# A change to a kernel

A Trainium2 kernel in raw Bass. Each change is traced through the code before it is run; then its result is given, and at the end why.

## The inputs

From the reference program:

~~~python
kernel_name = 'mk_cond_resid_d2_seqx_r4_969e3c'
~~~

The reference program's inputs, by name, type and shape:

~~~text
x: float32 [2, 1024, 256]
fside_Bx8_0: float32 [2, 8]
condB_sharedgateprob: float32 [2]
itok_B_0_2: int32 [2]
L0_cond_Wg: float32 [8, 256, 1024]
L0_cond_Wu: float32 [8, 256, 1024]
L0_cond_Wd: float32 [8, 1024, 256]
L0_cond_Sg: float32 [256, 1024]
L0_cond_Su: float32 [256, 1024]
L0_cond_Sd: float32 [1024, 256]
L1_cond_W1: float32 [256, 64]
L1_cond_b1: float32 [64]
L1_cond_v: float32 [64]
~~~

## The kernel

This version passes the check below. Parts that the changes do not touch are left out, as marked.

~~~python
from contextlib import ExitStack
from math import prod
import concourse.bass as bass
from concourse import mybir
F32 = mybir.dt.float32
F32R = mybir.dt.float32r
I32 = mybir.dt.int32
ALU = mybir.AluOpType
ACT = mybir.ActivationFunctionType
AX_X = mybir.AxisListType.X
P = 128
BANK = 512
# ... lines 13 to 16 left out
def cond_resid_kernel(nc, x, fside, shared_gate, prompt_type, Wg, Wu, Wd, Sg, Su, Sd, W1, b1, v, out):
    B, S, D = x.shape
    E, _, F = Wg.shape
    A = W1.shape[1]
    KD = D // P
    NT = S // BANK
# ... lines 23 to 25 left out
    PAIR = 2
    LAG = 2
    HB = LAG + 1
    WR = 3
# ... lines 30 to 35 stand in the diff
    XA = D + 2
    LANES = (0, 32, 64, 96)
    LANE = 32
    uses = [(e, f) for e in range(NEXP) for f in range(FT)]
    NU = len(uses)
    groups = [(b, n, n == 0, n == NU - 1) for b in range(B) for n in range(NU)]
    NG = len(groups)
    first_of_b = [b * NU for b in range(B)]
# ... lines 44 to 49 stand in the diff
    with ExitStack() as ctx:
        base = (nc.sbuf_base + 511) // 512 * 512
        cursor = [base]
        def place(name, shape, dt, offset):
            return nc.alloc_sbuf_tensor_at(name, shape, dt, offset=offset)
        def sb(name, shape, dt=F32):
            offset = cursor[0]
            cursor[0] += (prod(shape[1:]) * 4 + 31) // 32 * 32
            return place(name, shape, dt, offset)
# ... lines 59 to 62 left out
        def sem(name):
            return ctx.enter_context(nc.semaphore(name))
        xT = sb("xT", [P, B, KD, S])
# ... lines 66 to 72 left out
        s_tmp = [place(f"s_tmp{n}", [P, BANK], F32, l1_at[n // 2] + (2 * NP + n % 2) * BANK * 4) for n in range(4)]
        work_at = cursor[0]
        cursor[0] += 27 * BANK * 4
        wd = sb("wd", [P, DR, 2, DN, P], F32R)
        wq_at = cursor[0]
        wq = sb("wq", [P, WR, 2, NP, P], F32R)
        x_nat = place("x_nat", [P, B, NJ, D], F32, l1_at[1])
        silu0 = sb("silu0", [P, 2, BANK])
        silu1 = sb("silu1", [P, BANK])
        p7_sb = sb("p7_sb", [P, BANK])
        v_part = sb("v_part", [P, BANK])
        gate1 = sb("gate1", [P, BANK])
# ... lines 85 to 91 stand in the diff
        for t in range(NT):
            at = work_at + (13 + 2 * t * HB) * BANK * 4
            h_hi.append(place(f"h_hi{t}", [P, HB, BANK], F32R, at))
            h_lo.append(place(f"h_lo{t}", [P, HB, BANK], F32R, at + HB * BANK * 4))
        def piece(name, n, dt=F32):
            return place(name, [P, BANK], dt, work_at + n * BANK * 4)
# ... lines 98 to 101 left out
        LIES = {"a11": [(5, 6)], "s3": [(7, 8)], "s2": [(14, 17)],
                "a22": [(9, 10), (15, 18)], "a12": [(13, 16), (21, 24)],
                "s1": [(19, 22), (11, 12)], "s4": [(20, 23), (25, 26)]}
        c_hi = {q: [piece(f"{q}_hi{j}", n[0], F32R) for j, n in enumerate(LIES[q])] for q in LIES}
        c_lo = {q: [piece(f"{q}_lo{j}", n[1], F32R) for j, n in enumerate(LIES[q])] for q in LIES}
# ... lines 107 to 120 left out
        assert NT * A == P
        W1_sb = sb("W1_sb", [P, KD, 3 * A])
# ... lines 123 to 125 left out
        zero = sb("zero", [P, 1])
        warm = sb("warm", [P, 1])
        ident = sb("ident", [P, P])
        before = sb("before", [P, P])
        after = sb("after", [P, P])
# ... lines 131 to 162 left out
        for b in range(B):
            at = l1_at[b]
# ... lines 165 to 167 left out
            carry_r.append(place(f"carry_r{b}", [P, S], F32R, at))
            at += S * 4
            e_diag.append(place(f"e_diag{b}", [P, NJ, P], F32, at))
            at += S * 4
            attnT.append(place(f"attnT{b}", [P, BANK], F32, at))
            at += BANK * 4
            carry.append(place(f"carry{b}", [P, S], F32, at))
            at += S * 4
            for name, where in (("row", row), ("row_self", row_self), ("row_before", row_before),
                                ("row_after", row_after), ("neg", neg)):
                where.append(place(f"{name}{b}", [P, P], F32, at))
                at += P * 4
            neg_r.append(place(f"neg_r{b}", [2 * LANE, P], F32R, at))
            at += P * 4
            x1.append(place(f"x1_{b}", [P, NJ, XA], F32, at))
            assert at + NJ * XA * 4 <= l1_at[b] + 5 * S * 4 + (NJ * XA * 4 + 511) // 512 * 512 + S * 4
        pick = place("pick", [2 * LANE, NJ, P], F32R, wq_at)
        x2 = place("x2", [P, B, NJ, D], F32, wq_at + NJ * P * 4)
        assert (B * D + P) * NJ * 4 <= WR * 2 * NP * P * 4
        wq_kept = nc.dram_tensor("wq_kept", [NU, P, 2, NP, P], F32, kind="Internal").ap()
        wd_kept = nc.dram_tensor("wd_kept", [NU // PAIR, P, 2, DN, P], F32, kind="Internal").ap()
        acc_of = [banks(f"acc_of{t}", KD) for t in range(NT)]
        acc = [[acc_of[t][:, d, :] for t in range(NT)] for d in range(KD)]
# ... lines 191 to 201 left out
        const_step = sem("const_step")
# ... lines 203 to 208 left out
        xs_hi_done = [sem(f"xs_hi_done{b}") for b in range(B)]
        xs_split = [sem(f"xs_split{b}") for b in range(B)]
        staged_g = [sem(f"staged_g{s}") for s in range(RAWS)]
# ... lines 212 to 218 stand in the diff
        wd_fetched = [sem(f"wd_fetched{s}") for s in range(DR)]
        t_step = sem("t_step")
        gu0_hi_done = sem("gu0_hi_done")
# ... lines 222 to 226 left out
        d_hi_done = sem("d_hi_done")
        d_split = sem("d_split")
        td_step = sem("td_step")
        td_hi_done = sem("td_hi_done")
        td_split = sem("td_split")
# ... lines 232 to 242 left out
        down_done = [sem(f"down_done{t}") for t in range(NT)]
        acc_read = [sem(f"acc_read{t}") for t in range(NT)]
        sum_made = {q: sem(f"{q}_made") for q in ("s1", "s2", "s3", "s4")}
# ... lines 246 to 292 left out
        dve_steps(0, *FINISHED[0])
        dve_steps(1, "parg0", "parg1")
        for names in FINISHED[1:]:
# ... lines 296 to 302 stand in the diff
        COL = e_ps[:, 0:NJ]
        ROW = [ps[:, 0:P] for ps in (g_ps, acc[0][NT - 1])]
        BLK = [ps[:, 0:NJ] for ps in (e_ps, acc[1][NT - 1])]
        MAXB = [[e_ps, e_ps], [acc[d][NT - 1] for d in range(KD)]]
# ... lines 307 to 311 left out
        def down_weights(i, d):
            k, at = i // PAIR % DR, i % PAIR * KD + d
            return wd[:, k, 0, at], wd[:, k, 1, at]
        ABOUT = {"a11": 0, "a12": 2, "s4": 3, "s1": 4, "s3": 5, "s2": 6, "a22": 7}
        P_BANK = {"a11": acc[0][0][:], "s3": acc[1][0][:], "s2": acc[0][1][:]}
        TURN = acc[1][1][:]
        TURNS = ("a22", "a12", "s1", "s4")
# ... lines 319 to 324 left out
        def into(q, b):
            d, t = {"a12": (0, 0), "s4": (1, 0), "a22": (0, 1), "s1": (1, 1)}[q]
# ... lines 327 to 329 left out
        CONST_STEPS = 1 + 2 * NT + 2 + 4 + 2 + 1 + 3 + 1 + 1 + 1 + 1 + 6 + 3 + 3 + B * (2 + 4 + 6 + 3)
# ... lines 331 to 346 left out
        def load_w(queue, m, w, tiles, rows, sem):
            e, f = uses[m * PAIR]
            n = len(tiles)
            s, at, cols = m % RAWS, tiles[0] * P, slice((f + tiles[0]) * P, (f + tiles[0] + n) * P)
            queue.dma_start(raw[:, s, rows, at:at + n * P],
                            w[e % E][:, cols].rearrange("(k p) f -> p k f", p=P)).then_inc(sem, 16)
        def load_gu(queue, m):
            g, u = (Wg, Wu) if uses[m * PAIR][0] < E else ([Sg], [Su])
            load_w(queue, m, g, range(PAIR), slice(1, 3), staged_g[m % RAWS])
            load_w(queue, m, u, range(PAIR), slice(0, 4, 3), staged_u[m % RAWS])
# ... lines 357 to 364 stand in the diff
        def _(sp):
            for i in range(0, NJ // PIECE, NT):
                load_x(sp, 0, i)
            load_x(sp, 0, NJ // PIECE - 1)
            load_w(sp, 0, Wg, (1,), slice(1, 3), staged_g[0])
            load_w(sp, 0, Wu, (1,), slice(0, 4, 3), staged_u[0])
            for i in range(NJ // PIECE):
                sp.wait_ge(x_loaded[0][i], 16)
            load_gu(sp, 1)
            sp.dma_start(probs[:], fside.unsqueeze(0).broadcast_to([P, B, E])).then_inc(gates_loaded, 16)
            sp.dma_start(sg[:], shared_gate.unsqueeze(0).broadcast_to([P, B])).then_inc(gates_loaded, 16)
            load_d(sp, 0)
            for i in range(NJ // PIECE):
                load_x(sp, 1, i)
            load_d(sp, 1)
            sp.dma_start(ptype_i[:], prompt_type.unsqueeze(0).broadcast_to([P, B])).then_inc(l1_loaded, 16)
            sp.dma_start(W1_sb[:, :, A:2 * A], W1.rearrange("(k p) a -> p k a", p=P)).then_inc(l1_loaded, 16)
# ... lines 382 to 399 stand in the diff
                    sp.wait_ge(wd_stored[k % DR], (SP0 - 1 - k % DR) // DR * 16 + 16)
                    sp.wait_ge(down_done[1], (k - DR + 1) * PAIR)
                else:
                    q = "s4" if (p - DR) % 2 else "a12"
                    sp.wait_ge(c_used[q], p - DR + 1)
# ... lines 405 to 410 stand in the diff
                if n % PAIR == 0 and n:
                    fetch_d(n // PAIR - 1)
            fetch_d(SPS)
            for b in range(B):
                for i in range(NJ // PIECE):
                    sp.wait_ge(out_done, b * NJ + (i + 1) * PIECE)
                    sp.dma_start(out_dram[b, i], x2[:, b, i * PIECE:(i + 1) * PIECE, :]).then_inc(stored, 16)
            sp.wait_ge(stored, 16 * B * NJ // PIECE)
        @block.gpsimd
        def _(pool):
            steps = [0]
            t_steps = [0]
            def const(ins):
                steps[0] += 1
                ins.then_inc(const_step, 1)
                pool.wait_ge(const_step, steps[0])
# ... lines 427 to 430 left out
            nc.gpsimd.memset(zero[:], 0.0).then_inc(ones_ready, 1)
# ... lines 432 to 435 left out
            def split(src, hi, lo, n, hi_done, hi_count, lo_done):
                nc.gpsimd.tensor_tensor(hi, src, zero[:, 0:1].unsqueeze(2).broadcast_to([P, n, P]),
                                        ALU.add).then_inc(hi_done, 1)
                pool.wait_ge(hi_done, hi_count)
                nc.gpsimd.tensor_tensor(lo, src, hi.bitcast(F32), ALU.subtract).then_inc(lo_done, 1)
            def combine(s, cols):
                w = raw[:, s, :, cols]
                n = cols.stop - cols.start
                t_made(nc.gpsimd.tensor_tensor(w[:, 4:6, :], w[:, 1:4:2, :],
                                               w[:, 0:1, :].broadcast_to([P, 2, n]), ALU.subtract))
# ... lines 446 to 478 stand in the diff
                    pool.wait_ge(staged_g[s], (m // RAWS + 1) * 16)
                    pool.wait_ge(staged_u[s], (m // RAWS + 1) * 16)
                    combine(s, slice(0, PAIR * P))
                    return
                hi, lo = weights(0)
                w = raw[:, s, :, 0:P]
                pool.wait_ge(first_g, 16)
                split(w[:, 1:3, :], hi[:, 0:2, :], lo[:, 0:2, :], 2, gu0_hi_done, 1, gu0_split)
                pool.wait_ge(first_u, 16)
                combine(s, slice(0, P))
                split(w[:, 3:8, :], hi[:, 2:NP, :], lo[:, 2:NP, :], NP - 2, gu_hi_done, 1, gu_split)
# ... lines 490 to 496 stand in the diff
                const(nc.gpsimd.iota(lane_i[:], pattern=[[0, 1]], base=0, channel_multiplier=1))
# ... lines 498 to 508 stand in the diff
                const(nc.gpsimd.memset(score_col[:], 0.0))
                for side in range(NT):
                    const(nc.gpsimd.memset(W1_sb[:, :, 2 * side * A:(2 * side + 1) * A], 0.0))
                    const(nc.gpsimd.memset(v_sb[(1 - side) * A:(2 - side) * A, side:side + 1], 0.0))
                const(nc.gpsimd.iota(pos_i[:], pattern=[[P, NJ]], base=0, channel_multiplier=1))
                const(nc.gpsimd.tensor_copy(pos[:], pos_i[:]))
            def flags():
                pool.wait_ge(l1_loaded, (2 + 2 * NT) * 16)
                const(nc.gpsimd.tensor_copy(ptype[:], ptype_i[:]))
                const(nc.gpsimd.tensor_scalar(is_pre[:], ptype[:], 0.0, None, ALU.is_equal))
                const(nc.gpsimd.tensor_scalar(is_post[:], ptype[:], 1.0, None, ALU.is_equal))
# ... lines 520 to 531 stand in the diff
                const(nc.gpsimd.tensor_scalar(mask[:, b, :], ident[:], w_self[:, one], None, ALU.mult))
# ... lines 533 to 542 stand in the diff
                pool.wait_ge(gates_loaded, 2 * 16)
                nc.gpsimd.tensor_scalar(sg_rest[:], sg[:], -1.0, 1.0, ALU.mult, ALU.add).then_inc(gate_step, 1)
                nc.gpsimd.tensor_copy(gates[:, :, E:NEXP], sg[:].unsqueeze(2)).then_inc(gate_step, 1)
# ... lines 546 to 571 stand in the diff
                nc.gpsimd.tensor_tensor(carry_r[b][rows, half], carry[b][rows, half],
                                        carry_r[b][rows, half].bitcast(F32), ALU.subtract).then_inc(carry_done, 1)
            def sums_h(p):
# ... lines 575 to 577 left out
                if p:
                    pool.wait_ge(c_split["s2"], p)
                    pool.wait_ge(sum_made["s4"], p)
                nc.gpsimd.tensor_tensor(s3[:], a_own[:], a21[p % 2][:], ALU.subtract).then_inc(sum_made["s3"], 1)
                pool.wait_ge(sum_made["s3"], p + 1)
                pool.wait_ge(h_done[1], i + 2)
                nc.gpsimd.tensor_tensor(a21[p % 2][:], a21[p % 2][:], a_own[:], ALU.add).then_inc(sum_made["s1"], 1)
                pool.wait_ge(c_split["s3"], p + 1)
                nc.gpsimd.tensor_tensor(s3[:], a_own[:], s3[:], ALU.subtract).then_inc(sum_made["s2"], 1)
                pool.wait_ge(sum_made["s2"], p + 1)
                pool.wait_ge(h_done[0], i + 2)
                pool.wait_ge(c_split["a12"], p + 1)
                nc.gpsimd.tensor_tensor(a12[:], a12[:], s3[:], ALU.subtract).then_inc(sum_made["s4"], 1)
            def join():
                joins = [0]
                def joined_to(d, t, src):
                    dst = xT[:, 1, d, t * BANK:(t + 1) * BANK]
                    joins[0] += 1
                    nc.gpsimd.tensor_tensor(dst, dst, src, ALU.add).then_inc(joined, 1)
# ... lines 597 to 604 left out
            for b in range(B):
                pool.wait_ge(p_done[3], end_of_b[b] + 1)
                nc.gpsimd.memset(x1[b][:, :, D:XA], 1.0).then_inc(x1_ones, 1)
                nc.gpsimd.memset(e_diag[b][:].bitcast(F32), 0.0).then_inc(diag_zeroed, 1)
# ... lines 609 to 614 stand in the diff
            pool.wait_ge(diag_zeroed, B)
            rows = slice(0, 2 * LANE)
            nc.gpsimd.tensor_tensor(pick[:], blk_same[rows, :].unsqueeze(2).broadcast_to([2 * LANE, NJ, P]),
                                    zero[rows, 0:1].unsqueeze(2).broadcast_to([2 * LANE, NJ, P]),
                                    ALU.add).then_inc(pick_made, 1)
# ... lines 620 to 626 left out
        def _(act):
            load_x(act, 0, 1)
            load_w(act, 0, Wg, (0,), slice(1, 3), first_g)
            load_w(act, 0, Wu, (0,), slice(0, 4, 3), first_u)
            act.wait_ge(ones_ready, 2)
            nc.scalar.activation(warm[:], zero[:], ACT.Silu).then_inc(warm_done, 1)
            def copy_xT(b, *blocks):
                for t, k in blocks:
                    act.wait_ge(xT_done, (b * NT + t) * KD + k + 1)
                    nc.scalar.activation(xT[:, b, k, t * BANK:(t + 1) * BANK], acc[k][t][:],
                                         ACT.Copy).then_inc(xT_copied, 1)
            def round_x(b, q):
                if q in SQ:
                    act.wait_ge(s_done[b], SQ[q] + 1)
                elif b == 0:
                    act.wait_ge(xT_done, BLOCK[q][0] * KD + BLOCK[q][1] + 1)
                nc.scalar.activation(xs_hi[b][:, XQ[q], :], x_source(b, q), ACT.Copy).then_inc(xs_hi_done[b], 1)
            def round_w(n):
                act.wait_ge(t_step, 3 * (n // PAIR + 2 if n >= PAIR else n + 1))
                if n >= WR:
                    act.wait_ge(p_done[3], n - WR + 1)
                    act.wait_ge(wq_stored[n % WR], n // WR * 16)
                s, j = n // PAIR % RAWS, n % PAIR
# ... lines 650 to 655 stand in the diff
                    act.wait_ge(h_done[0], i - 1)
                elif i >= 2:
                    act.wait_ge(h_split[0], i - 1)
                elif i == 1:
                    act.wait_ge(xs_split[0], XQ[5] + 1)
                nc.scalar.activation(v_ps[i % 2][:], g_ps[:], ACT.Copy).then_inc(seeded, 1)
# ... lines 662 to 666 left out
            def keep_p7(i):
# ... lines 668 to 670 left out
                nc.scalar.activation(p7_sb[:], e_ps[:], ACT.Copy).then_inc(p7_copied, 1)
            def keep_v(i):
# ... lines 673 to 675 left out
                nc.scalar.activation(v_part[:], v_ps[i % 2][:], ACT.Copy).then_inc(v_copied, 1)
# ... lines 677 to 681 left out
            def round_h(t, i):
                act.wait_ge(h_done[t], i + 1)
                if i >= HB:
                    act.wait_ge(down_done[t], i - HB + 1)
                nc.scalar.activation(h_hi[t][:, i % HB, :], h_of(t, i), ACT.Copy).then_inc(h_hi_done[t], 1)
            def round_c(q, p):
                hi = home(q, p)[0]
# ... lines 689 to 691 left out
                elif q == "s2" or (q, p) == ("a22", 1):
                    act.wait_ge(down_done[1], NU - 1)
                elif (q, p) == ("a12", 1):
                    act.wait_ge(down_done[1], NU)
                elif q in ("a12", "s1", "s4"):
                    act.wait_ge(down_done[1], NU if (q, p) in (("s1", 0), ("s4", 0)) else NU - 2)
# ... lines 698 to 710 left out
                else:
                    act.wait_ge(sum_made[q], p + 1)
                    src = {"s1": a21[p % 2], "s2": s3, "s3": s3, "s4": a12}[q]
                nc.scalar.activation(hi, src[:], ACT.Copy).then_inc(c_hi_done[q], 1)
# ... lines 715 to 717 left out
            def copy_col(b):
                act.wait_ge(col_done, b + 1)
                n = len(LANES)
                nc.scalar.activation(score_col[:, b, 0:n * LANE].rearrange("p (n j) -> p n j", j=LANE)[:, :, 0:NJ],
                                     COL.unsqueeze(1).broadcast_to([P, n, NJ]), ACT.Copy).then_inc(col_ready, 1)
            def copy_row(b):
                act.wait_ge(row_done, b + 1)
                nc.scalar.activation(row[b][:], ROW[b], ACT.Copy).then_inc(row_copied, 1)
                nc.scalar.activation(row_self[b][:], ROW[b], ACT.Identity,
                                     bias=f_self[:, b:b + 1]).then_inc(row_copied, 1)
            def copy_max(n):
                act.wait_ge(max_done, n + 1)
                nc.scalar.activation(carry[0][:, n * BANK:(n + 1) * BANK], MAXB[0][n][:],
                                     ACT.Copy).then_inc(max_copied, 1)
            def copy_x1(b, *banks):
                for n in banks:
                    act.wait_ge(x1_done, b * NB + n + 1)
                    nc.scalar.activation(x1[b][:, n * JB:(n + 1) * JB, 0:D],
                                         X1[b][n][:].rearrange("p (j d) -> p j d", d=D),
                                         ACT.Copy).then_inc(x1_copied, 1)
# ... lines 738 to 740 left out
            def copy_sum(b):
                act.wait_ge(sum_done, b + 1)
                nc.scalar.activation(blk_sum[:, b, :], SUM[b], ACT.Copy).then_inc(sum_rounded, 1)
            def exp_carry(b, blocks):
                act.wait_ge(dve_l1, DVE_L1["bias", b])
                for j in blocks:
                    n, at = j * P // BANK, slice(j * P % BANK, j * P % BANK + P)
# ... lines 748 to 755 left out
            def round_carry(b, n):
# ... lines 757 to 759 left out
                nc.scalar.activation(carry_r[b][:, half], carry[b][:, half], ACT.Copy).then_inc(carry_rounded, 1)
# ... lines 761 to 793 left out
            nc.scalar.activation(weights(1)[0][:, 0:2, :], raw[:, 0, 1:3, P:PAIR * P], ACT.Copy).then_inc(gu1_hi_done, 1)
# ... lines 795 to 803 left out
            for i in range(NU):
# ... lines 805 to 808 left out
                elif i == 2:
# ... lines 810 to 813 left out
                elif i == 1:
# ... lines 815 to 821 left out
                if i == 1:
                    copy_xT(1, (1, 0))
                if i in round_at and i:
# ... lines 825 to 830 stand in the diff
                    round_c("s2", p - 1)
                seed(i + 1)
                gate_second(i)
                first_bank(L1_STEP.get(i))
                if p:
                    round_c("s4", p - 1)
# ... lines 837 to 843 left out
            def odd(i, p):
# ... lines 845 to 849 left out
                if p == SPS:
                    act.wait_ge(c_used["a11"], SPS)
                    nc.scalar.activation(res[:], P_BANK["a11"], ACT.Copy).then_inc(p1_kept, 1)
# ... lines 853 to 886 left out
        def _(dve):
# ... lines 888 to 908 left out
            def rest_x(b, q):
# ... lines 910 to 912 left out
                nc.vector.tensor_tensor(xs_lo[b][:, XQ[q], :], x_source(b, q),
                                        xs_hi[b][:, XQ[q], :].bitcast(F32), ALU.subtract).then_inc(xs_split[b], 1)
            def rest_w(n):
# ... lines 916 to 918 left out
                hi, lo = weights(n)
                s, j = n // PAIR % RAWS, n % PAIR
                part = slice(2 if n == 1 else 0, NP)
                nc.vector.tensor_tensor(lo[:, part, :], raw[:, s, 1 + part.start:8, j * P:(j + 1) * P],
                                        hi[:, part, :].bitcast(F32), ALU.subtract).then_inc(gu_split, 1)
            rest_x(0, 1)
            rest_x(0, 2)
            dve.wait_ge(xT_done, KD + 1)
# ... lines 927 to 939 left out
            nc.vector.tensor_tensor(weights(1)[1][:, 0:2, :], raw[:, 0, 1:3, P:PAIR * P],
                                    weights(1)[0][:, 0:2, :].bitcast(F32), ALU.subtract).then_inc(gu1_split, 1)
# ... lines 942 to 948 left out
            def second_gate(i):
# ... lines 950 to 953 left out
                nc.vector.tensor_tensor(gate1[:], e_ps[:], v_part[:], ALU.add).then_inc(gate1_done, 1)
            def second_up(i):
                dve.wait_ge(p_done[5], i + 1)
                dve.wait_ge(p7_copied, i + 1)
                nc.vector.tensor_tensor(up1[:], v_ps[i % 2][:], p7_sb[:], ALU.add).then_inc(up1_done, 1)
            def hidden_second(i):
                dve.wait_ge(silu1_done, i + 1)
                dve.wait_ge(up1_done, i + 1)
                if i >= NU:
                    r, p = i - NU, (i - NU) // PAIR
                    if i == NU:
                        dve.wait_ge(gu_split, NU)
                        dve.wait_ge(d_split, NU)
                        dve.wait_ge(td_split, NU // PAIR)
# ... lines 968 to 971 left out
                    else:
                        dst = a_own
                        dve.wait_ge(c_split["a11"], p + 1)
                        if p < SPS:
                            dve.wait_ge(sum_made["s3"], p + 1)
# ... lines 977 to 984 left out
            def hidden_first(i):
# ... lines 986 to 989 left out
                else:
                    r, p = i - NU, (i - NU) // PAIR
                    if r % PAIR == 0:
                        dst = a_own[:]
                        if p:
                            dve.wait_ge(c_split["a22"], p)
                            dve.wait_ge(sum_made["s2"], p)
                    else:
                        dst = a12[:]
                        if p:
                            dve.wait_ge(c_split["s4"], p)
                nc.vector.scalar_tensor_tensor(out=dst, in0=silu0[:, i % 2, :], scalar=gate_of(i),
                                               in1=v_ps[i % 2][:], op0=ALU.mult, op1=ALU.mult).then_inc(h_done[0], 1)
            def rest_c(q, p):
                src = {"a11": a_own, "a22": a_own, "a12": a12, "s1": a21[p % 2], "s2": s3,
                       "s3": a21[p % 2] if p == SPS else s3, "s4": a12}[q]
                hi, lo = home(q, p)
                dve.wait_ge(c_hi_done[q], p + 1)
                nc.vector.tensor_tensor(lo, src[:], hi.bitcast(F32), ALU.subtract).then_inc(c_split[q], 1)
            def empty(i):
# ... lines 1010 to 1016 left out
                nc.vector.tensor_tensor(dst, TURN, dst, ALU.add).then_inc(emptied, 1)
            def rest_h(t, i):
                dve.wait_ge(h_hi_done[t], i + 1)
                nc.vector.tensor_tensor(h_lo[t][:, i % HB, :], h_of(t, i), h_hi[t][:, i % HB, :].bitcast(F32),
                                        ALU.subtract).then_inc(h_split[t], 1)
            def add_acc(t, i):
                b = groups[i][0]
                half = slice(t * BANK, (t + 1) * BANK)
                dve.wait_ge(down_done[t], NU + (PAIR if b else 0))
# ... lines 1026 to 1028 left out
                for d in range(KD):
                    nc.vector.tensor_tensor(xT[:, b, d, half], acc[d][t][:], xT[:, b, d, half],
                                            ALU.add).then_inc(acc_read[t], 1)
# ... lines 1032 to 1047 left out
                step_done("before", b, nc.vector.tensor_tensor_scan(
                    row_before[b][:, 1:P], row[b][:, 0:P - 1], row[b][:, 0:P - 1], NEG_INF, ALU.max, ALU.max))
                step_done("after", b, nc.vector.tensor_tensor_scan(
                    row_after[b][:, P - 2::-1], row[b][:, P - 1:0:-1], row[b][:, P - 1:0:-1], NEG_INF,
                    ALU.max, ALU.max))
# ... lines 1053 to 1109 left out
            def rest_sum(b):
                rows = slice(LANES[1], LANES[1] + LANE)
                dve.wait_ge(sum_rounded, b + 1)
                nc.vector.tensor_tensor(blk_sum[rows, b, :], SUM[b][rows, :], blk_sum[rows, b, :].bitcast(F32),
                                        ALU.subtract).then_inc(sum_copied, 1)
            def finish(b, blocks):
                for j in blocks[::HEAD]:
# ... lines 1117 to 1124 left out
                    for i in range(HEAD):
                        nc.vector.scalar_tensor_tensor(out=x2[:, b, j + i, :], in0=pair[:, i, 0:D],
                                                       scalar=rden[:, b, j + i:j + i + 1], in1=x1[b][:, j + i, 0:D],
                                                       op0=ALU.mult, op1=ALU.add).then_inc(out_done, 1)
            def second_layer(k):
                if k == 1:
                    dve.wait_ge(const_step, CONST_STEPS)
                    block_maxima(0)
                elif k == 2:
                    maxima_beside(0)
                elif k == 3:
                    max_joins(0)
                elif k == 4:
                    negative_maxima(0)
                elif k in (5, 6):
                    spread_out(0, k - 5)
            def second_layer_bank(k):
                if k == 3:
                    carried_maxima(0)
                elif k in (6, 7):
                    prob_args(0, k - 6)
            for i in range(NU):
# ... lines 1147 to 1149 left out
                elif i >= NT and i - 1 in round_at:
# ... lines 1151 to 1160 left out
                if i == 2:
                    dve.wait_ge(xT_copied, len(BLOCK) + KD * NT)
                for q in COMBINE_X1.get(i, ()):
                    combine_x(1, q)
                for q in REST_X1.get(i, ()):
# ... lines 1166 to 1172 stand in the diff
                hidden_second(i)
                second_layer_bank(L1_STEP.get(i))
                if p == 0:
                    c12, c22 = into("s4", 1), into("s1", 1)
                    nc.vector.tensor_tensor(c12, c12, c22, ALU.subtract).then_inc(x_less, 1)
# ... lines 1178 to 1181 left out
                if p:
                    rest_c("s4", p - 1)
# ... lines 1184 to 1187 left out
            def odd(i, p):
# ... lines 1189 to 1192 left out
                if p == 0:
                    add_acc(0, end_of_b[0])
                if p < SPS:
                    rest_c("s3", p)
                else:
                    dve.wait_ge(p1_kept, 1)
                    c11 = xT[:, 1, 0, 0:BANK]
                    nc.vector.tensor_tensor(c11, P_BANK["a11"], c11, ALU.add).then_inc(res_step, 1)
                    dve.wait_ge(c_used["s2"], SPS)
                    nc.vector.tensor_tensor(res[:], P_BANK["s2"], res[:], ALU.add).then_inc(res_step, 1)
                hidden_first(i)
                if p == SPS:
                    dve.wait_ge(joined, NT)
                    dve.wait_ge(res_step, 2)
                    nc.vector.tensor_tensor(res[:], P_BANK["s3"], res[:], ALU.add).then_inc(res_step, 1)
# ... lines 1208 to 1231 left out
        def _(pe):
# ... lines 1233 to 1249 left out
            def product(q, i, ps, start):
# ... lines 1251 to 1253 left out
                hi, lo = weights(i)
# ... lines 1255 to 1292 left out
            def down(t, i):
                b, n, first, end = groups[i]
                pe.wait_ge(d_split, n + 1)
                if first:
                    pe.wait_ge(xT_copied, len(BLOCK) + KD * (t + 1))
# ... lines 1298 to 1301 left out
                mm.then_inc(down_done[t], 1)
            def down_sum(q, p, ps, start, stop):
                k = SP0 + p
                pe.wait_ge(wd_fetched[k % DR], (p // DR + 1) * 16)
# ... lines 1306 to 1308 left out
            def own_sum(q, p):
                if p == 0:
                    pe.wait_ge(acc_read[1 if q == "s2" else 0], KD)
                down_sum(q, p, P_BANK[q], p == 0, p == SPS - 1)
            def turn_sum(i):
                q, pairs = turn_of(i)
                if i == FIRST_TURN:
                    pe.wait_ge(acc_read[1], KD)
# ... lines 1317 to 1320 left out
            def last_pair():
                k, done = SP0 + SPS, {}
                pe.wait_ge(wd_fetched[k % DR], (SPS // DR + 1) * 16)
                for f in range(PAIR):
                    for t in range(NT):
# ... lines 1326 to 1336 left out
                        mm.then_inc(down_done[t], 1)
            def attn(b):
                for t in range(NT):
                    pe.wait_ge(acc_read[t], KD * (b + 1))
# ... lines 1341 to 1423 left out
            def first_bank(k):
                if k is not None and k != 5:
                    pe.wait_ge(gate1_done, L1_AT + L1_EVERY * k + 1)
# ... lines 1427 to 1438 left out
            def second_bank(k):
                if k in (1, 2, 3):
                    pe.wait_ge(silu0_done, L1_AT + L1_EVERY * k + 2)
# ... lines 1442 to 1458 left out
            for i in range(NG):
                if i == L1_AT:
                    pe.wait_ge(const_step, CONST_STEPS)
# ... lines 1462 to 1531 left out
~~~

## The check

Each version is built for the chip and then run in the instruction-level simulator with its race detector on. The run must end, and the outputs must be finite and agree with the reference within bounds. A version can fail by a data race, a semaphore race, a deadlock, NaN or inf, wrong values, a read of memory that it has not written, or a refusal by the build. The simulator fills memory that was never written with NaN and refuses most reads of bytes that still belong to an earlier tile. The race detector takes semaphore waits and drains, with what follows from them, as order. Queue order serves between TensorE's matmuls and transposes, except in the row-tile case below; on another engine it does not order a compute instruction's write after an earlier compute instruction's read, whatever the distance. It also counts as data races, when nothing orders them, two engines on one PSUM bank and 32-partition quadrant, reads included; two matmuls from different row tiles of one tiling mode into one bank and quadrant; and two Pool instructions in which different Q7 cores both read or both write the same 16 partitions, the cores being counted from each operand's start partition. A wait on an engine's compute instruction covers its earlier compute instructions. Most reads of SBUF or PSUM bytes last written under another tensor's name are refused, padding included.

## Change 1, to the kernel above

~~~diff
--- before.py
+++ after.py
@@ -30,6 +30,7 @@
     DR = 3
     DN = 8
     RAWS = 2
+    RAWD = 3
     JB = BANK // D
     NB = NJ // JB
     PIECE = 2
@@ -44,6 +45,7 @@
     end_of_b = [(b + 1) * NU - 1 for b in range(B)]
     SP0 = NU // PAIR
     SPS = NU // PAIR - 1
+    KEEP = 3
     round_at = {n - WR: n for n in range(WR, NU)}
     x_dram = x.rearrange("b (h j p) d -> b h p j d", p=P, j=PIECE)
     out_dram = out.rearrange("b (h j p) d -> b h p j d", p=P, j=PIECE)
@@ -85,7 +87,7 @@
         up1 = sb("up1", [P, BANK])
         res = sb("res", [P, BANK])
         raw = place("raw", [P, RAWS, 8, PAIR * P], F32, work_at)
-        raw_d = place("raw_d", [P, RAWS, DN, P], F32, work_at + 8 * BANK * 4)
+        raw_d = [place(f"raw_d{n}", [P, DN, P], F32, work_at + at * BANK * 4) for n, at in enumerate((8, 10, 25))]
         blank = place("blank", [P, BANK], F32R, work_at + 12 * BANK * 4)
         h1 = place("h1", [P, BANK], F32, work_at + 12 * BANK * 4)
         h_hi, h_lo = [], []
@@ -212,7 +214,7 @@
         staged_u = [sem(f"staged_u{s}") for s in range(RAWS)]
         first_g = sem("first_g")
         first_u = sem("first_u")
-        staged_d = [sem(f"staged_d{s}") for s in range(RAWS)]
+        staged_d = [sem(f"staged_d{s}") for s in range(RAWD)]
         wq_stored = [sem(f"wq_stored{s}") for s in range(WR)]
         wd_stored = [sem(f"wd_stored{s}") for s in range(DR)]
         wq_fetched = [sem(f"wq_fetched{s}") for s in range(WR)]
@@ -296,7 +298,8 @@
             dve_steps(0, *names)
         for names in FINISHED:
             dve_steps(1, *names)
-        L1_AT = end_of_b[0] + LAG + 1
+        ADD_AT = end_of_b[0] + LAG + 1
+        L1_AT = NU + 32
         L1_EVERY = 2
         L1_STEP = {L1_AT + L1_EVERY * k: k for k in range(8)}
         X1 = [[e_ps, g_ps, g_ps, e_ps], [g_ps, v_ps[1], g_ps, e_ps]]
@@ -357,8 +360,8 @@
         def load_d(queue, m):
             e, f = uses[m * PAIR]
             d = Wd[e] if e < E else Sd
-            queue.dma_start(raw_d[:, m % RAWS, 0:PAIR * KD, :].rearrange("p (j k) d -> p j (k d)", k=KD),
-                            d[f * P:(f + PAIR) * P, :].rearrange("(j p) d -> p j d", p=P)).then_inc(staged_d[m % RAWS], 16)
+            queue.dma_start(raw_d[m % RAWD][:, 0:PAIR * KD, :].rearrange("p (j k) d -> p j (k d)", k=KD),
+                            d[f * P:(f + PAIR) * P, :].rearrange("(j p) d -> p j d", p=P)).then_inc(staged_d[m % RAWD], 16)
         def load_x(queue, b, i):
             queue.dma_start(x_nat[:, b, i * PIECE:(i + 1) * PIECE, :], x_dram[b, i]).then_inc(x_loaded[b][i], 16)
         @block.sync
@@ -382,18 +385,21 @@
             for t in range(NT):
                 sp.dma_start(b1_sb[t * A:(t + 1) * A, :], b1.unsqueeze(1)).then_inc(l1_loaded, 16)
                 sp.dma_start(v_sb[t * A:(t + 1) * A, t:t + 1], v.unsqueeze(1)).then_inc(l1_loaded, 16)
+            def keep_d(k):
+                sp.wait_ge(td_split, k + 1)
+                if k + RAWD < NU // PAIR:
+                    load_d(sp, k + RAWD)
+                sp.dma_start(wd_kept[k], wd[:, k % DR].bitcast(F32)).then_inc(wd_stored[k % DR], 16)
             for n in range(NU):
                 m = n // PAIR + RAWS
                 sp.wait_ge(gu_split, n + 1)
                 if n % PAIR == PAIR - 1 and m < NU // PAIR:
                     load_gu(sp, m)
                 sp.dma_start(wq_kept[n], wq[:, n % WR].bitcast(F32)).then_inc(wq_stored[n % WR], 16)
-                if n % PAIR == PAIR - 1:
-                    k = n // PAIR
-                    sp.wait_ge(td_split, k + 1)
-                    if m < NU // PAIR:
-                        load_d(sp, m)
-                    sp.dma_start(wd_kept[k], wd[:, k % DR].bitcast(F32)).then_inc(wd_stored[k % DR], 16)
+                if n == 1:
+                    load_d(sp, 2)
+                if n % PAIR == 0 and n // PAIR >= KEEP:
+                    keep_d(n // PAIR - KEEP)
             def fetch_d(p):
                 k = SP0 + p
                 if p < DR:
@@ -405,6 +411,9 @@
                 sp.dma_start(wd[:, k % DR].bitcast(F32), wd_kept[p]).then_inc(wd_fetched[k % DR], 16)
             for n in range(NU):
                 i = NU + n
+                k = i // PAIR - KEEP
+                if n % PAIR == 0 and k < NU // PAIR:
+                    keep_d(k)
                 sp.wait_ge(wq_stored[i % WR], (NU - 1 - i % WR) // WR * 16 + 16)
                 sp.wait_ge(p_done[3], i - WR + 1)
                 sp.dma_start(wq[:, i % WR].bitcast(F32), wq_kept[n]).then_inc(wq_fetched[i % WR], 16)
@@ -446,33 +455,33 @@
                 t_made(nc.gpsimd.tensor_tensor(w[:, 6, :], w[:, 3, :], w[:, 4, :], ALU.add))
                 t_made(nc.gpsimd.tensor_tensor(w[:, 7, :], w[:, 2, :], w[:, 6, :], ALU.subtract))
             def split_d(n):
-                s, j = n // PAIR % RAWS, n % PAIR
-                if j == 0:
-                    pool.wait_ge(staged_d[s], (n // PAIR // RAWS + 1) * 16)
-                if n >= DR * PAIR:
-                    pool.wait_ge(down_done[1], n - DR * PAIR + 1)
-                    pool.wait_ge(wd_stored[n // PAIR % DR], n // PAIR // DR * 16)
-                k, own = n // PAIR % DR, slice(j * KD, (j + 1) * KD)
-                hi, lo = wd[:, k, 0, own, :], wd[:, k, 1, own, :]
-                nc.gpsimd.tensor_tensor(hi, raw_d[:, s, own, :], zero[:, 0:1].unsqueeze(2).broadcast_to([P, KD, P]),
+                if n == 0:
+                    pool.wait_ge(staged_d[0], 16)
+                own = slice(n * KD, (n + 1) * KD)
+                hi, lo = wd[:, 0, 0, own, :], wd[:, 0, 1, own, :]
+                nc.gpsimd.tensor_tensor(hi, raw_d[0][:, own, :], zero[:, 0:1].unsqueeze(2).broadcast_to([P, KD, P]),
                                         ALU.add).then_inc(d_hi_done, 1)
                 pool.wait_ge(d_hi_done, n + 1)
-                nc.gpsimd.tensor_tensor(lo, raw_d[:, s, own, :], hi.bitcast(F32), ALU.subtract).then_inc(d_split, 1)
+                nc.gpsimd.tensor_tensor(lo, raw_d[0][:, own, :], hi.bitcast(F32), ALU.subtract).then_inc(d_split, 1)
+            def rest_d(k):
+                own = slice(0, PAIR * KD)
+                pool.wait_ge(d_hi_done, PAIR + k)
+                nc.gpsimd.tensor_tensor(wd[:, k % DR, 1, own, :], raw_d[k % RAWD][:, own, :],
+                                        wd[:, k % DR, 0, own, :].bitcast(F32), ALU.subtract).then_inc(d_split, PAIR)
             td_steps = [0]
             def sums_d(k):
                 def td_made(ins):
                     td_steps[0] += 1
                     ins.then_inc(td_step, 1)
                     pool.wait_ge(td_step, td_steps[0])
-                w = raw_d[:, k % RAWS]
+                w = raw_d[k % RAWD]
                 td_made(nc.gpsimd.tensor_tensor(w[:, 4:6, :], w[:, 1:4:2, :], w[:, 0:2, :], ALU.subtract))
                 td_made(nc.gpsimd.tensor_tensor(w[:, 6, :], w[:, 3, :], w[:, 4, :], ALU.subtract))
                 td_made(nc.gpsimd.tensor_tensor(w[:, 7, :], w[:, 2, :], w[:, 6, :], ALU.subtract))
-                hi, lo = wd[:, k % DR, 0, 4:DN, :], wd[:, k % DR, 1, 4:DN, :]
-                nc.gpsimd.tensor_tensor(hi, w[:, 4:DN, :], zero[:, 0:1].unsqueeze(2).broadcast_to([P, DN - 4, P]),
-                                        ALU.add).then_inc(td_hi_done, 1)
+            def rest_td(k):
                 pool.wait_ge(td_hi_done, k + 1)
-                nc.gpsimd.tensor_tensor(lo, w[:, 4:DN, :], hi.bitcast(F32), ALU.subtract).then_inc(td_split, 1)
+                nc.gpsimd.tensor_tensor(wd[:, k % DR, 1, 4:DN, :], raw_d[k % RAWD][:, 4:DN, :],
+                                        wd[:, k % DR, 0, 4:DN, :].bitcast(F32), ALU.subtract).then_inc(td_split, 1)
             def combine_pair(m):
                 s = m % RAWS
                 if m:
@@ -490,7 +499,7 @@
                 pool.wait_ge(staged_g[s], 16)
                 pool.wait_ge(staged_u[s], 16)
                 combine(s, slice(P, PAIR * P))
-            def constants():
+            def edges():
                 for m, sign in ((before, 1), (after, -1)):
                     const(nc.gpsimd.affine_select(out=m[:], in_=ones[:], compare_op=ALU.is_gt, fill=0.0, base=0,
                                                   pattern=[[sign, P]], channel_multiplier=-sign))
@@ -498,11 +507,13 @@
                 const(nc.gpsimd.iota(to_i[:], pattern=[[1, NJ]], base=0, channel_multiplier=0))
                 const(nc.gpsimd.tensor_copy(lane[:], lane_i[:]))
                 const(nc.gpsimd.tensor_copy(to[:], to_i[:]))
+            def lanes():
                 for at in LANES[1:]:
                     const(nc.gpsimd.tensor_scalar(lane[at:at + LANE, :], lane[at:at + LANE, :], -float(at), None, ALU.add))
                 const(nc.gpsimd.tensor_scalar(lane_used[:], lane[:], float(NJ), None, ALU.is_lt))
                 for m, compare in ((blk_before, ALU.is_gt), (blk_after, ALU.is_lt), (blk_same, ALU.is_equal)):
                     const(nc.gpsimd.tensor_scalar(m[:], to[:], lane[:, 0:1], lane_used[:, 0:1], compare, ALU.mult))
+            def blanks():
                 const(nc.gpsimd.affine_select(out=eye[:], in_=ones[:, 0:NJ * NJ].rearrange("p (i j) -> p i j", j=NJ),
                                               compare_op=ALU.is_equal, fill=0.0, base=0,
                                               pattern=[[1, NJ], [-1, NJ]], channel_multiplier=0))
@@ -520,12 +531,13 @@
                 const(nc.gpsimd.tensor_scalar(w_before[:], is_post[:], -1.0, 1.0, ALU.mult, ALU.add))
                 const(nc.gpsimd.tensor_scalar(w_after[:], is_pre[:], -1.0, 1.0, ALU.mult, ALU.add))
                 const(nc.gpsimd.tensor_tensor(w_self[:], is_pre[:], is_post[:], ALU.add))
+            def biases():
                 for flag, w in ((f_before, w_before), (f_after, w_after), (f_self, w_self)):
                     const(nc.gpsimd.tensor_scalar(flag[:], w[:], 1.0, -NEG_INF, ALU.subtract, ALU.mult))
                 const(nc.gpsimd.tensor_tensor(cnt_slope[:], w_before[:], w_after[:], ALU.subtract))
                 const(nc.gpsimd.tensor_scalar(cnt_rest[:], w_after[:], float(S - 1), None, ALU.mult))
                 const(nc.gpsimd.tensor_tensor(cnt_rest[:], cnt_rest[:], w_self[:], ALU.add))
-            def masks(b):
+            def mask_of(b):
                 one = slice(b, b + 1)
                 const(nc.gpsimd.tensor_scalar(cnt[:, b, :], pos[:], cnt_slope[:, one], cnt_rest[:, one],
                                               ALU.mult, ALU.add))
@@ -533,10 +545,13 @@
                 for m, w in ((before, w_before), (after, w_after)):
                     const(nc.gpsimd.tensor_scalar(mask_part[:], m[:], w[:, one], None, ALU.mult))
                     const(nc.gpsimd.tensor_tensor(mask[:, b, :], mask[:, b, :], mask_part[:], ALU.add))
+            def block_masks(b):
+                one = slice(b, b + 1)
                 for m, one_way, other_way in ((blk_mask, blk_before, blk_after), (blk_mask_to, blk_after, blk_before)):
                     const(nc.gpsimd.tensor_scalar(m[:, b, :], one_way[:], w_before[:, one], None, ALU.mult))
                     const(nc.gpsimd.tensor_scalar(blk_part[:], other_way[:], w_after[:, one], None, ALU.mult))
                     const(nc.gpsimd.tensor_tensor(m[:, b, :], m[:, b, :], blk_part[:], ALU.add))
+            def mask_ends(b):
                 for m in (mask[:, b, :], blk_mask[:, b, :], blk_mask_to[:, b, :]):
                     const(nc.gpsimd.tensor_scalar(m, m, 1.0, -NEG_INF, ALU.subtract, ALU.mult))
             def make_gates():
@@ -546,26 +561,32 @@
                 pool.wait_ge(gate_step, 2)
                 nc.gpsimd.tensor_tensor(gates[:, :, 0:E], probs[:], sg_rest[:].unsqueeze(2).broadcast_to([P, B, E]),
                                         ALU.mult).then_inc(gate_step, 1)
-            EXTRA = {13: constants, 17: flags, 21: lambda: masks(0), 25: lambda: masks(1)}
             combine_pair(0)
             for n in range(NU):
-                if n in EXTRA:
-                    EXTRA[n]()
                 if n % PAIR == 0 and n + PAIR < NU:
                     combine_pair(n // PAIR + 1)
                 if n == 0:
                     make_gates()
-                split_d(n)
+                if n < PAIR:
+                    split_d(n)
                 if n == 0:
                     hi, lo = weights(PAIR)
                     pool.wait_ge(gu_hi_done, PAIR + 1)
                     pool.wait_ge(gu_split, PAIR)
                     nc.gpsimd.tensor_tensor(lo[:], raw[:, 1, 1:8, 0:P], hi[:].bitcast(F32), ALU.subtract).then_inc(gu_split, 1)
-                if n == 3:
-                    sums_d(0)
-                if n % PAIR and n > 1:
-                    sums_d(n // PAIR)
-            assert steps[0] == CONST_STEPS
+                k = n // PAIR - 1
+                if n % PAIR == 0:
+                    if k >= 1:
+                        rest_d(k)
+                    if k >= 1:
+                        rest_td(k - 1)
+                elif k >= 0:
+                    sums_d(k)
+            last = NU // PAIR - 1
+            rest_d(last)
+            rest_td(last - 1)
+            sums_d(last)
+            rest_td(last)
             def rest_carry(b, n):
                 half, rows = slice(n * BANK, (n + 1) * BANK), slice(LANES[2], LANES[2] + LANE)
                 pool.wait_ge(carry_rounded, b * NT + n + 1)
@@ -609,6 +630,25 @@
                 if b == 0:
                     for p in range(SPS):
                         sums_h(p)
+                        if p in range(1, 12):
+                            pool.wait_ge(sum_made["s4"], p + 1)
+                        if p == 1:
+                            edges()
+                        elif p == 2:
+                            lanes()
+                        elif p == 3:
+                            blanks()
+                        elif p == 4:
+                            flags()
+                        elif p == 5:
+                            biases()
+                        elif p in (6, 9):
+                            mask_of(p // 8)
+                        elif p in (7, 10):
+                            block_masks(p // 8)
+                        elif p in (8, 11):
+                            mask_ends(p // 11)
+                    assert steps[0] == CONST_STEPS
                     join()
             pool.wait_ge(p_done[3], NG)
             pool.wait_ge(x1_ones, B)
@@ -650,6 +690,17 @@
                 part = slice(2 if n == 1 else 0, NP)
                 nc.scalar.activation(weights(n)[0][:, part, :], raw[:, s, 1 + part.start:8, j * P:(j + 1) * P],
                                      ACT.Copy).then_inc(gu_hi_done, 1)
+            def round_d(k):
+                act.wait_ge(staged_d[k % RAWD], (k // RAWD + 1) * 16)
+                if k >= DR:
+                    act.wait_ge(down_done[1], (k - DR + 1) * PAIR)
+                    act.wait_ge(wd_stored[k % DR], k // DR * 16)
+                own = slice(0, PAIR * KD)
+                nc.scalar.activation(wd[:, k % DR, 0, own, :], raw_d[k % RAWD][:, own, :], ACT.Copy).then_inc(d_hi_done, 1)
+            def round_td(k):
+                act.wait_ge(td_step, 3 * (k + 1))
+                nc.scalar.activation(wd[:, k % DR, 0, 4:DN, :], raw_d[k % RAWD][:, 4:DN, :],
+                                     ACT.Copy).then_inc(td_hi_done, 1)
             def seed(i):
                 act.wait_ge(p_done[1], i + 1)
                 if i >= NU + 2:
@@ -825,6 +876,10 @@
                     round_w(round_at[i])
                 for q in ROUND_X1.get(i, ()):
                     round_x(1, q)
+                if i % PAIR:
+                    round_td(i // PAIR)
+                elif i:
+                    round_d(i // PAIR)
             def even(i, p):
                 if p:
                     round_c("s1", p - 1)
@@ -1166,7 +1221,7 @@
                     rest_x(1, q)
             def even(i, p):
                 second_gate(i)
-                if i == L1_AT:
+                if i == ADD_AT:
                     add_acc(1, end_of_b[0])
                 empty(i - 1)
                 second_up(i)
~~~

### Trace

1. Hunks in order.
   - Constants: `RAWD = 3`, `KEEP = 3`.
   - `raw_d` becomes three tiles at work banks 8, 10 and 25.
   - `staged_d` gets three semaphores.
   - `L1_AT` moves to `NU + 32`; the old value stays as `ADD_AT`.
   - `load_d` uses `m % RAWD`.
   - SP stores `wd_kept` late through `keep_d`, and `load_d(sp, 2)` comes at n == 1.
   - Pool's `split_d` serves n = 0, 1 only. `rest_d`, `sums_d` and `rest_td` serve the remainder.
   - The constant builders are cut into pieces and called at p = 1..11 between `sums_h` calls.
   - ACT gains `round_d` and `round_td` at the loop's end. DVE's `add_acc(1, ...)` tests `ADD_AT`.

2. Space. One work bank is 2048 B. `raw` holds 2·8·256·4 = 16384 B, banks 0 to 7. Each `raw_d` is 8·128·4 = 4096 B, two banks: 8-9, 10-11, 25-26. `blank` and `h1` are at 12. The h tiles run from 13 to 24 (HB = 3). The area has 27 banks, so 25 and 26 fit inside. They are shared only with an `s4` home of the second batch, as far as printed lines show.

3. Can `s4` reach banks 25/26 while `raw_d[2]` is still read? `round_c("s4", p)` waits `sum_made["s4"]`, a Pool instruction after `rest_td(last)` in Pool's program. `rest_td(last)` itself waited for ACT's last read. The c tile is wholly written before it is read. For banks 8 to 10, `hidden_second(NU)` waits `td_split, NU // PAIR`, and s3 and a22 come after it.

4. Staging slots. Loads 0 and 1 come early, 2 at n = 1, and k+3 in `keep_d(k)` after `td_split >= k + 1`. That count implies `rest_td(k)` and Pool's earlier reads, and through `td_hi_done` and `d_hi_done` ACT's reads. ACT waits `staged_d[k % 3] >= (k//3+1)*16`; Pool inherits this through `d_hi_done`. For k = 0 Pool waits 16 itself. The next increment to the same semaphore follows `td_split`, so no two loads share it in flight.

5. Coverage of `keep_d`. In the first half n = 6 gives k = 0, and n = NU-2 gives SP0-4. In the second half n = 0, 2, 4 give SP0-3, SP0-2, SP0-1. `fetch_d(0), (1), (2)` come at n = 2, 4, 6, each after the store of the slot it replaces. Its wait `(SP0-1-k%DR)//DR*16+16` equals 16 times the slot's number of stores.

6. Slots of `wd`. `round_d(3)` waits `down_done[1] >= 2` (groups 0, 1) and `wd_stored[0] >= 16` (store of 0). In general group 2k-5 is the last user of super-pair k-3, and (k-2)*2 covers it. `rest_d`, `round_td` and `rest_td` follow from that through `d_hi_done` and `td_step`. Columns 0:4 and 4:8 of both parts are written before the store, since `td_split` comes last.

7. Counts. `d_hi_done`: 2 from Pool, then one per k >= 1, so `PAIR + k` is exact. Could ACT's first increment satisfy Pool's wait for 2 in `split_d(1)`? `round_d(1)` is at ACT i = 2, behind `round_td(0)` at i = 1, which waits `td_step >= 3`, produced at Pool n = 3. Pool has passed `split_d(1)` by then, so that mix-up is ruled out. `d_split`: 2, then 2 per k, ending at NU; the PE wait n+1 is met by the right pair.

8. Does ACT waiting on a later Pool index close a cycle?
   - First: `round_td(0)` at ACT 1 needs Pool n = 3, thus `combine_pair(2)` at n = 2, thus `load_gu(2)` at SP n = 1 with `gu_split >= 2`.
   - Pool n = 0 also needs `gu_hi_done >= 3`, so the rounding of weights 2 must precede the end of ACT i = 1. That call is in left-out lines.
   - Middle: `round_td(k)` at ACT 2k+1 needs Pool 2k+3, which needs `rest_d(k)` (ACT 2k), `rest_td(k-1)` (ACT 2k-1) and `load_gu(k+2)` at SP 2k+1. That load needs `gu_split` 2k+2, whose weight is rounded at ACT 2k-2 and finished at DVE 2k-1.
   - SP at 2k waits `td_split >= k-2`, given at Pool 2k-2.
   - `round_d(k)` at ACT 2k needs `keep_d(k-3)` at SP 2k; SP there needs `gu_split` 2k+1, from DVE 2k-2. `down_done` (k-2)*2 comes at about PE 2k-3.
   - Last: Pool's tail runs `rest_d(last)` (ACT NU-2), `sums_d(last)`, then `rest_td(last)` (ACT NU-1). The printed edges have no cycle.

9. PE's `down` of group 2k at PE 2k+2 needs `rest_d(k)` at Pool 2k+2, which needs ACT 2k. ACT 2k does not need PE 2k+2.

10. Same-engine hazards on Pool. `sums_d(k+3)` writes planes 4:8 that `rest_td(k)` read. The order runs `td_split`, SP, load, `staged_d`, ACT, `d_hi_done`, `rest_d(k+3)`, `sums_d(k+3)`. `td_made` waits after each sum. All operands span 128 partitions, so no foreign Q7 core is involved.

11. Constants. `flags` has 6 steps, `biases` 6, and per b there are 6 + 6 + 3 = 15, matching `B * (2 + 4 + 6 + 3)`. Indices: 6//8, 9//8 = 0, 1; 7//8, 10//8 = 0, 1; 8//11, 11//11 = 0, 1. `one` is defined in both functions that use it. The order edges, lanes, blanks, flags, biases keeps each producer first. The assert needs SPS >= 12; NU is not printed.

12. Readers of the constants: PE waits `CONST_STEPS` at `L1_AT`, DVE at k == 1, ACT through PE's results. Pool reaches p = 11 with h of group NU+23, while PE blocks at NU+32, nine groups later. The c buffers for p = 11 are used before that. The eight layer steps need NU+46 < 2·NU, again an unprinted size. `L1_AT` keeps its parity, and `gate1_done` waits are written relative to it. Placement of mask scratch is in left-out lines.

13. New operands: ACT Copy from SBUF F32 to SBUF F32R is the form `round_w` uses; Pool subtracts from SBUF. `rest_d` increments a compute semaphore by 2. The Trainium skill's overview says compute semaphores increment by 1, DMA ones by 16. Nothing printed shows that the builder enforces it, and every other compute increment is 1, so this stays a build risk.

14. Weighing. No race, bad count or cycle follows from the printed lines. The riskiest new access is ACT overwriting `wd` in `round_d`; `act.wait_ge(wd_stored[k % DR], k // DR * 16)` with the `down_done[1]` wait closes it. What is left is the increment of 2 and the unprinted NU. The forecast is a pass.

Verdict before the run: it passes the check (chance of passing: 73 in 100).

### Result

The version passed the check. It also gave the right result on a Trainium2 chip.

## Why change 1 passed

A near version failed with a data race:

~~~text
RaceCondition: Serialization hazard (Pool instruction with Q7 core 2 reading SBUF partitions 32-47 then Pool instruction with Q7 core 0 reading SBUF partitions 32-47): the earlier instruction is Pool instruction #330 and engine Pool is only synchronized with Pool instructions through #329 when the current instruction issues; two Q7 cores both reading, or both writing, the same 16 SBUF partitions at the same time can corrupt data and hang the Pool engine (seen on trn2 hardware). Make the Pool engine wait for the earlier instruction's completion before it issues the current one.
Earlier instruction:
[cut]
~~~

From that version to this one:

~~~diff
--- before.py
+++ after.py
@@ -631,4 +631,6 @@
                     for p in range(SPS):
                         sums_h(p)
+                        if p in range(1, 12):
+                            pool.wait_ge(sum_made["s4"], p + 1)
                         if p == 1:
                             edges()
~~~

The riskiest point is a Pool pair in the moved constants. `sums_h(p)` ends with `a12[:] - s3[:]` over all 128 partitions, incrementing `sum_made["s4"]` with no Pool wait after it. At p == 2, `lanes()` comes next. Its first instruction works on `lane[at:at + LANE, :]` with at = 32. Q7 cores are counted from the operand's start partition, so core 0 serves partitions 32-47 there. In the full-height subtraction core 2 serves them.

The line that keeps it right is `pool.wait_ge(sum_made["s4"], p + 1)`, placed between the two. The near version differs only by lacking that wait and its `if`. Its message names core 2, then core 0, both reading 32-47, with Pool synchronised only through #329 while the earlier instruction is #330. Likely #330 is the `s4` subtraction of p = 2 and the later one the first `tensor_scalar` of `lanes()`; the message as printed names no operands.

Inside the pieces, `const` waits after each instruction. The rule comes from the message and the check's text. The GPSIMD page adds that consecutive Pool instructions are no barrier between cores. This version also gave the right result on a chip.

The trace in hindsight. The forecast was right, but no step reached the deciding wait. Step 10, headed "Same-engine hazards on Pool", says "All operands span 128 partitions, so no foreign Q7 core is involved". That holds for `sums_d`, not for the Pool code the diff moves: `lanes()` uses 32-partition slices at 32, 64 and 96 right after `sums_h(2)`. Step 14 names `round_d` as "The riskiest new access"; the near run puts it at the Pool core pair. The counts in steps 4 to 9, 11 and 12 hold when recounted. Step 8 relied on a left-out rounding call, steps 3 and 12 on left-out placements, steps 11 and 12 on an unprinted NU. The result settles that SPS is at least 12 and that `then_inc(d_split, PAIR)` is accepted.

To carry over. When Pool work is moved, check the instruction now in front of each partition-sliced Pool operand: if a different Q7 core served those partitions there, both reading or both writing them, Pool needs a wait that covers that instruction, or an explicit drain, first.
